# A change to a kernel

A Trainium2 kernel in Tile. Each change is traced through the code before it is run; then its result is given, and at the end why.

## The reference

~~~python
import numpy as np
import jax
import jax.numpy as jnp
def _softmax(x, axis=-1):
    return jax.nn.softmax(x, axis=axis)
def _gelu(x):
    return jax.nn.gelu(x, approximate=True)
def _silu(x):
    return jax.nn.silu(x)
def _sigmoid(x):
    return jax.nn.sigmoid(x)
def _layernorm(x, axis=-1, eps=1e-5):
    m = jnp.mean(x, axis=axis, keepdims=True)
    v = jnp.var(x, axis=axis, keepdims=True)
    return (x - m) / jnp.sqrt(v + eps)
def _scatter_add(tgt, idx, src, axis=0):
    return tgt.at[idx].add(src)
def _segment_sum(src, seg, n):
    return jax.ops.segment_sum(src, seg, n)
kernel_name = 'mk_adj_preln_d2_adj_512_f85b59'
def setup_inputs(seed: int = 0):
    np.random.seed(seed)
    _w = jnp.asarray
    def _rec_inputs():
        import jax
        import jax.numpy as jnp
        _gk = jax.random.key(seed)
        x = -0.0003929 + 0.9999 * jax.random.normal(jax.random.fold_in(_gk, 1), (128, 128, 512), jnp.float32)
        _w = (1.0 + jnp.arange(128, dtype=jnp.float32)) ** -0.5
        _w = _w / _w.mean()
        _pij = jnp.clip(0.0625 * _w[:, None] * _w[None, :], 0.0, 1.0)
        _a = jax.random.uniform(jax.random.fold_in(_gk, 2), (128, 128)) < _pij
        _a = jnp.logical_or(_a, jnp.swapaxes(_a, -1, -2))
        _a = jnp.logical_or(_a, jnp.eye(128, dtype=bool))
        _af = _a.astype(jnp.float32)
        _af = _af * jax.random.uniform(jax.random.fold_in(_gk, 3), (128, 128), jnp.float32, 0.05, 1)
        adj = _af
        return x, adj
    x, adj = _rec_inputs()
    def _L0_gnn_setup():
        import jax, jax.numpy as jnp
        import numpy as np
        B, N, F_IN, F_OUT = (16, 2048, 512, 512)
        key = jax.random.key(seed)
        k1, k2, k3 = jax.random.split(key, 3)
        x = jax.random.normal(k1, (B, N, F_IN), dtype=jnp.float32)
        adj = jax.random.uniform(k2, (N, N), dtype=jnp.float32)
        bound = np.sqrt(6.0 / F_OUT)
        weight = jax.random.uniform(k3, (F_IN, F_OUT), dtype=jnp.float32, minval=-bound, maxval=bound)
        bias = jnp.zeros((F_OUT,), dtype=jnp.float32)
        return {'x': x, 'adj': adj, 'weight': weight, 'bias': bias}
    _L0_gnn_all = _L0_gnn_setup()
    _L0_gnn_in = {k: v for k, v in _L0_gnn_all.items() if k in ('weight', 'bias', )}
    del _L0_gnn_all
    def _L1_gnn_setup():
        import jax, jax.numpy as jnp
        import numpy as np
        B, N, D, H = (4, 2048, 512, 8)
        HD = D // H
        key = jax.random.key(seed)
        ks = jax.random.split(key, 10)
        x = jax.random.normal(ks[0], (B, N, D), dtype=jnp.float32)
        adj = (jax.random.uniform(ks[1], (N, N)) < 0.1).astype(jnp.float32)
        s = 1.0 / np.sqrt(D)
        Wq = jax.random.normal(ks[2], (D, D), dtype=jnp.float32) * s
        Wk = jax.random.normal(ks[3], (D, D), dtype=jnp.float32) * s
        Wv = jax.random.normal(ks[4], (D, D), dtype=jnp.float32) * s
        Wo = jax.random.normal(ks[5], (D, D), dtype=jnp.float32) * s
        bq = jnp.zeros((D,), jnp.float32)
        bk = jnp.zeros((D,), jnp.float32)
        bv = jnp.zeros((D,), jnp.float32)
        bo = jnp.zeros((D,), jnp.float32)
        return {'x': x, 'adj': adj, 'Wq': Wq, 'bq': bq, 'Wk': Wk, 'bk': bk, 'Wv': Wv, 'bv': bv, 'Wo': Wo, 'bo': bo}
    _L1_gnn_all = _L1_gnn_setup()
    _L1_gnn_in = {k: v for k, v in _L1_gnn_all.items() if k in ('Wq', 'bq', 'Wk', 'bk', 'Wv', 'bv', 'Wo', 'bo', )}
    del _L1_gnn_all
    return {
        "x": x,
        "adj": adj,
        "L0_gnn_weight": _L0_gnn_in["weight"],
        "L0_gnn_bias": _L0_gnn_in["bias"],
        "L1_gnn_Wq": _L1_gnn_in["Wq"],
        "L1_gnn_bq": _L1_gnn_in["bq"],
        "L1_gnn_Wk": _L1_gnn_in["Wk"],
        "L1_gnn_bk": _L1_gnn_in["bk"],
        "L1_gnn_Wv": _L1_gnn_in["Wv"],
        "L1_gnn_bv": _L1_gnn_in["bv"],
        "L1_gnn_Wo": _L1_gnn_in["Wo"],
        "L1_gnn_bo": _L1_gnn_in["bo"],
    }
def reference(x, adj, L0_gnn_weight, L0_gnn_bias, L1_gnn_Wq, L1_gnn_bq, L1_gnn_Wk, L1_gnn_bk, L1_gnn_Wv, L1_gnn_bv, L1_gnn_Wo, L1_gnn_bo):
    import jax
    import jax.numpy as jnp
    def _L0_gnn_ref(x, adj, weight, bias):
        import jax, jax.numpy as jnp
        import numpy as np
        B, N, F_IN, F_OUT = (16, 2048, 512, 512)
        deg = adj.sum(axis=1)
        deg_inv_sqrt = jnp.where(deg > 0, jax.lax.rsqrt(deg), 0.0)
        norm_adj = adj * deg_inv_sqrt[:, None] * deg_inv_sqrt[None, :]
        support = jnp.einsum('bni,io->bno', x, weight)
        output = jnp.einsum('nm,bmo->bno', norm_adj, support)
        return output + bias
    def _L1_gnn_ref(x, adj, Wq, bq, Wk, bk, Wv, bv, Wo, bo):
        import jax, jax.numpy as jnp
        import numpy as np
        B, N, D, H = (4, 2048, 512, 8)
        HD = D // H
        b, n, d = x.shape
        q = (x @ Wq + bq).reshape(b, n, H, HD)
        k = (x @ Wk + bk).reshape(b, n, H, HD)
        v = (x @ Wv + bv).reshape(b, n, H, HD)
        scores = jnp.einsum('bqhd,bkhd->bhqk', q, k) / jnp.sqrt(jnp.float32(HD))
        scores = scores + (1.0 - adj)[None, None, :, :] * -1000000000.0
        attn = jax.nn.softmax(scores, axis=-1)
        out = jnp.einsum('bhqk,bkhd->bqhd', attn, v).reshape(b, n, d)
        return out @ Wo + bo
    h = jnp.maximum(_layernorm(x, axis=-1), 0.0)
    x = x + _L0_gnn_ref(h, adj, L0_gnn_weight, L0_gnn_bias)
    h = jnp.maximum(_layernorm(x, axis=-1), 0.0)
    x = x + _L1_gnn_ref(h, adj, L1_gnn_Wq, L1_gnn_bq, L1_gnn_Wk, L1_gnn_bk, L1_gnn_Wv, L1_gnn_bv, L1_gnn_Wo, L1_gnn_bo)
    return x
~~~

## The kernel

This version passes the check below.

~~~python
from contextlib import ExitStack
import concourse.bass as bass
import concourse.tile as tile
from concourse import mybir
from concourse.masks import make_identity
from concourse._compat import with_exitstack
F32 = mybir.dt.float32
U16 = mybir.dt.uint16
AF = mybir.ActivationFunctionType
ALU = mybir.AluOpType
AX = mybir.AxisListType
EPS = 1e-5
NEG = 1e9
A11, A12, S1, A22, S2, S3, S4 = range(7)
W11, T1, W21, T2, W22, T3, T4 = range(7)
P1, P5, P2, P6, P3, P7, P4 = PRODUCTS = (
    (A11, W11),
    (S1, T1),
    (A12, W21),
    (S2, T2),
    (S4, W22),
    (S3, T3),
    (A22, T4),
)
LEFT_AT = {A11: 0, A12: 4, S1: 11, A22: 18, S2: 25, S3: 29, S4: 33}
RIGHT_AT = {W11: 0, T1: 4, W21: 11, T2: 18, W22: 22, T3: 29, T4: 33}
SLOTS = 40
WINOGRAD_LEFT = ((4, 0, 1, True), (1, 1, 3, False), (5, 1, 0, True), (6, 2, 5, True))
WINOGRAD_RIGHT = ((4, 3, 1, True), (1, 1, 0, True), (5, 3, 1, True), (6, 2, 5, True))
PHASES = (((0, 0, 0), (3, 6, 1), (2, 2, 2), (1, 1, 3)), ((6, 3, 3), (5, 5, 0)), ((4, 4, 0),))
FIRST_LEFT = ((4, 0, 3, False), (5, 2, 3, True), (6, 1, 0, True), (2, 0, 2, False), (1, 1, 3, False))
FIRST_RIGHT = ((4, 0, 3, False), (5, 1, 3, True), (6, 2, 0, True), (1, 0, 1, False), (2, 2, 3, False))
SEVEN = ((3, 6, 0, 0), (0, 5, 0, 1), (2, 3, 0, 2), (1, 0, 0, 3), (4, 4, 1, 0), (5, 2, 1, 1), (6, 1, 1, 2))
def twice(t, at, n):
    return t[:, at[0] + n : at[1] + n + 1 : at[1] - at[0], :]
def combine_one(engine, t, at, step):
    out, x, y, minus = step
    engine.tensor_tensor(twice(t, at, out), twice(t, at, x), twice(t, at, y), ALU.subtract if minus else ALU.add)
def combine_within(engine, t, at, steps):
    for step in steps:
        combine_one(engine, t, at, step)
@with_exitstack
def kernel_body(
    ctx: ExitStack,
    tc: tile.TileContext,
    x: bass.AP,
    adj: bass.AP,
    w0: bass.AP,
    b0: bass.AP,
    wq: bass.AP,
    bq: bass.AP,
    wk: bass.AP,
    bk: bass.AP,
    wv: bass.AP,
    bv: bass.AP,
    wo: bass.AP,
    bo: bass.AP,
    out: bass.AP,
):
    nc = tc.nc
    B, N, D = x.shape
    P = 128
    H = 8
    HD = D // H
    NC = D // P
    GB = 4
    NG = B // GB
    SCALE = HD ** -0.5
    const = ctx.enter_context(tc.tile_pool(name="const", bufs=1))
    wp = ctx.enter_context(tc.tile_pool(name="wp", bufs=1))
    dp = ctx.enter_context(tc.tile_pool(name="dp", bufs=1, space=bass.MemoryType.DRAM))
    xp = ctx.enter_context(tc.tile_pool(name="xp", bufs=8))
    hp = ctx.enter_context(tc.tile_pool(name="hp", bufs=2))
    op = ctx.enter_context(tc.tile_pool(name="op", bufs=1))
    qp = ctx.enter_context(tc.tile_pool(name="qp", bufs=1))
    ap = ctx.enter_context(tc.tile_pool(name="ap", bufs=1))
    sp = ctx.enter_context(tc.tile_pool(name="sp", bufs=6))
    ps_c = ctx.enter_context(tc.tile_pool(name="ps_c", bufs=1, space=bass.MemoryType.PSUM))
    ps_t = ctx.enter_context(tc.tile_pool(name="ps_t", bufs=2, space=bass.MemoryType.PSUM))
    def small_bank(name):
        return ps_t.tile([P, 512], F32, tag="bank", name=name)
    bank = {k: ps_c.tile([P, 512], F32, tag=f"bank_{k}", name=f"bank_{k}") for k in ("a0", "a1", "d0", "d1", "b", "c")}
    turn = [0]
    att_buf = [ap.tile([P, H, P], F32, tag=f"att{b}", name=f"att{b}") for b in range(GB)]
    planes = ap.tile([P, H * P], F32, tag="planes", name="planes")
    planes_dram = [dp.tile([P, 2, H * P], U16, tag=f"planes_{b}", name=f"planes_{b}") for b in range(GB)]
    adj_sb, an = (att_buf[2][:, i, :] for i in range(2))
    bias_part, ones = planes[:, 0:D], planes[:, D : D + P]
    nc.sync.dma_start(adj_sb, adj)
    xts = {}
    def load_x(g, halves=(0, 1)):
        for half in halves:
            t = xts[g, half] = xp.tile([P, 2, D], F32, tag="xt", name=f"xt_{g}_{half}")
            b = g * GB + 2 * half
            nc.sync.dma_start(t, x[b : b + 2].rearrange("b n f -> n b f"))
    w_sb, w_dram = {}, {}
    w_buf = [wp.tile([P, SLOTS, P], F32, tag=f"w{i}", name=f"w{i}") for i in range(3)]
    class Weight:
        def __init__(self, t):
            self.t = t
        def blocks(self, k):
            return self.t[:, RIGHT_AT[k] : RIGHT_AT[k] + 4, :].rearrange("p (c r) f -> p c (r f)", c=2)
        def slot(self, k, n):
            return self.t[:, RIGHT_AT[k] + n, :]
    def blocks_in_dram(w):
        return w.rearrange("(k c p) (o f) -> k o p c f", p=P, c=2, f=256)
    def load_w(name, w, t):
        w_sb[name] = Weight(t)
        for k, row, column in ((W11, 0, 0), (W21, 1, 0), (T1, 0, 1), (W22, 1, 1)):
            nc.sync.dma_start(w_sb[name].blocks(k), blocks_in_dram(w)[row, column])
    def keep_w(name):
        w_dram[name] = dp.tile([P, SLOTS, P], F32, tag=f"w_{name}", name=f"wd_{name}")
        nc.sync.dma_start(w_dram[name], w_sb[name].t)
    reloads = []
    def next_buffer():
        reloads.append(None)
        return w_buf[(len(reloads) - 1) % 3]
    def reload_w(name):
        w_sb[name] = Weight(next_buffer())
        nc.sync.dma_start(w_sb[name].t, w_dram[name])
    def load_b(name, b):
        t = const.tile([P, D], F32, name=f"b_{name}")
        nc.sync.dma_start(t, b.partition_broadcast(P))
        return t
    xts[0, 0] = xp.tile([P, 2, D], F32, tag="xt", name="xt_0_0")
    for b in range(2):
        nc.sync.dma_start(xts[0, 0][:, b, :], x[b])
    load_w("0", w0, w_buf[0])
    load_x(0, (1,))
    b0_bc = load_b("0", b0)
    load_x(1)
    load_w("q", wq, w_buf[1])
    bqk = const.tile([P, 2, NC], F32, name="bqk")
    with nc.allow_non_contiguous_dma(reason="two bias vectors, once"):
        nc.sync.dma_start(bqk[:, 0, :], bq.rearrange("(c p) -> p c", p=P))
        nc.sync.dma_start(bqk[:, 1, :], bk.rearrange("(c p) -> p c", p=P))
    load_w("k", wk, w_buf[2])
    bo_bc = load_b("o", bo)
    bv_c = const.tile([P, NC], F32, name="bv_c")
    with nc.allow_non_contiguous_dma(reason="one bias vector, once"):
        nc.sync.dma_start(bv_c, bv.rearrange("(c p) -> p c", p=P))
    load_x(2)
    ident = const.tile([P, P], F32, name="ident")
    mhalf = const.tile([P, 2], F32, name="mhalf")
    ant = const.tile([P, N], F32, name="ant")
    msk = const.tile([P, N], F32, name="msk")
    warm = const.tile([P, 1], F32, name="warm")
    def constants():
        nc.vector.memset(mhalf, -0.5)
        nc.vector.memset(ones, 1.0)
        nc.scalar.activation(warm, mhalf[:, 0:1], AF.Exp)
        make_identity(nc, ident)
        deg = const.tile([P, 1], F32, name="deg")
        nc.vector.tensor_reduce(deg, adj_sb, AX.X, ALU.add)
        degc = const.tile([P, 1], F32, name="degc")
        nc.vector.tensor_scalar(degc, deg, 1.1754944e-38, None, ALU.max)
        dis = const.tile([P, 1], F32, name="dis")
        nc.gpsimd.tensor_tensor(dis, degc, mhalf[:, 0:1], ALU.pow)
        pos = const.tile([P, 1], F32, name="pos")
        nc.vector.tensor_scalar(pos, deg, 0.0, None, ALU.is_gt)
        nc.vector.tensor_scalar(msk, adj_sb, 1.0, NEG, ALU.subtract, ALU.mult)
        ln1(0, 0, (0,))
        ln1(0, 0, (1,))
        disz = const.tile([P, 1], F32, name="disz")
        nc.vector.tensor_tensor(disz, dis, pos, ALU.mult)
        nc.vector.tensor_scalar(an, adj_sb, disz, None, ALU.mult)
        gcn_norm(0, 0)
        gcn_norm(0, 1)
        spin(9)
        pt_an = small_bank("pt_an")
        nc.tensor.transpose(pt_an[:, :N], an, ident)
        nc.vector.tensor_scalar(ant, pt_an[:, :N], disz, None, ALU.mult)
    def combine_w(name, engine, steps=(0, 1, 2, 3)):
        t = w_sb[name].blocks
        for k in steps:
            out, x, y, f = (
                (T3, W22, T1, ALU.subtract),
                (T2, T3, W11, ALU.add),
                (T4, W21, T2, ALU.subtract),
                (T1, T1, W11, ALU.subtract),
            )[k]
            engine.tensor_tensor(t(out), t(x), t(y), f)
    INNER = [((T1, W22), step) for step in FIRST_RIGHT[:3]]
    INNER += [((W21, T4), WINOGRAD_RIGHT[0])]
    INNER += [((T1, W22), step) for step in FIRST_RIGHT[3:]]
    INNER += [((W21, T4), step) for step in WINOGRAD_RIGHT[1:]]
    def combine_inner(name, engine, steps=range(9)):
        for k in steps:
            pair, step = INNER[k]
            combine_one(engine, w_sb[name].t, tuple(RIGHT_AT[b] for b in pair), step)
    wo_rows = []
    def load_wo():
        for y in range(2):
            t = xp.tile([P, 2, D], F32, tag="xt", name=f"wo_{y}")
            nc.sync.dma_start(t, wo[y * 256 : (y + 1) * 256].rearrange("(c p) f -> p c f", p=P))
            wo_rows.extend((t[:, 0], t[:, 1]))
    def output_bias_part(c):
        part = bias_part
        if c == 0:
            nc.vector.tensor_scalar(part, wo_rows[0], bv_c[:, 0:1], None, ALU.mult)
        else:
            nc.vector.scalar_tensor_tensor(part, wo_rows[c], bv_c[:, c : c + 1], part, ALU.mult, ALU.add)
    def output_bias():
        pb = small_bank("pb")
        nc.tensor.matmul(pb, ones, bias_part, start=True, stop=True)
        nc.vector.tensor_tensor(bo_bc, pb, bo_bc, ALU.add)
    third = att_buf[3][:, 0:NC].rearrange("p c f -> p (c f)")
    class Norm:
        def __init__(self, src, name):
            self.src = src
            self.st = sp.tile([P, 2, 6], F32, tag="st", name=f"st_{name}")
            self.mv = sp.tile([P, 2, 2], F32, tag="mv", name=f"mv_{name}")
            self.ve = sp.tile([P, 2], F32, tag="ve", name=f"ve_{name}")
            self.rs = sp.tile([P, 2], F32, tag="rs", name=f"rs_{name}")
            self.nb = sp.tile([P, 2], F32, tag="nb", name=f"nb_{name}")
        def scale(self, js):
            c = slice(js[0], js[-1] + 1)
            for j in js:
                nc.vector.bn_stats(self.st[:, j, :], self.src[:, j, :])
                nc.vector.bn_aggr(self.mv[:, j, :], self.st[:, j, :])
            nc.vector.tensor_scalar(self.ve[:, c], self.mv[:, c, 1], EPS, None, ALU.add)
            nc.gpsimd.tensor_tensor(self.rs[:, c], self.ve[:, c], mhalf[:, c], ALU.pow)
            for j in js:
                nc.gpsimd.tensor_scalar(
                    self.nb[:, j : j + 1], self.mv[:, j, 0:1], self.rs[:, j : j + 1], -1.0, ALU.mult, ALU.mult
                )
    def normalised(src, j, norm, name, start=False):
        rs, nb = norm.rs, norm.nb
        if start:
            h = third
        else:
            h = hp.tile([P, D], F32, tag="h", name=name)
        nc.scalar.activation(h, src[:, j, :], AF.Relu, bias=nb[:, j : j + 1], scale=rs[:, j : j + 1])
        return h
    def add_bias(t, bias):
        nc.gpsimd.tensor_tensor(t, t, bias.unsqueeze(1).to_broadcast([P, t.shape[1], D]), ALU.add)
    class Operands:
        def __init__(self, name):
            self.t = op.tile([P, SLOTS, P], F32, tag=name, name=name)
        def blocks(self, i):
            return self.t[:, LEFT_AT[i] : LEFT_AT[i] + 4, :].rearrange("p (c j) n -> p c j n", c=2)
        def slot(self, i, n):
            return self.t[:, LEFT_AT[i] + n, :]
        def blocks_of(self, b):
            half, j = divmod(b, 2)
            x, y = ((A11, A12), (S1, A22))[half]
            step = LEFT_AT[y] - LEFT_AT[x]
            t = self.t[:, LEFT_AT[x] : LEFT_AT[x] + 2 * step, :].rearrange("p (y s) n -> p y s n", y=2)
            return t[:, :, j : j + 3 : 2, :]
        def combine(self, engine, inner=True, then=None, within=None):
            t, then, within = self.blocks, then or engine, within or engine
            engine.tensor_tensor(t(S3), t(A11), t(S1), ALU.subtract)
            engine.tensor_tensor(t(S1), t(S1), t(A22), ALU.add)
            then.tensor_tensor(t(S2), t(S1), t(A11), ALU.subtract)
            then.tensor_tensor(t(S4), t(A12), t(S2), ALU.subtract)
            if inner:
                combine_within(within, self.t, (LEFT_AT[S1], LEFT_AT[S4]), FIRST_LEFT)
                combine_within(within, self.t, (LEFT_AT[A12], LEFT_AT[A22]), WINOGRAD_LEFT)
    op_mix, op_norm, op_att = (Operands(f"op_{k}") for k in "aho")
    tail = []
    class Projection:
        def __init__(self, a, w, region, weights_stay, first=None, inner=True, whole=None):
            self.a, self.w, self.region, self.stay, self.first = a, w, region, weights_stay, first
            self.inner, self.whole = inner, whole if inner else None
        def matmul(self, out, left, right, start):
            lhsT, rhs = (right, left) if self.stay else (left, right)
            nc.tensor.matmul(out, lhsT, rhs, start=start, stop=True, skip_group_check=True)
        def product(self, out, product, fresh):
            i, k = product
            out = out.rearrange("p (r f) -> p r f", r=2)
            left, right = self.left.blocks(i), self.right.blocks(k)
            for c in range(2):
                for r in range(2):
                    start = fresh and c == 0 and r == 0
                    if self.stay:
                        self.matmul(out[:, r], left[:, c], right[:, c, r * P : (r + 1) * P], start)
                    else:
                        self.matmul(out[:, r], left[:, c, r, :], right[:, c, :], start)
        def seven(self, product, fresh):
            i, k = product
            for x, y, b, place in SEVEN:
                self.matmul(
                    bank[f"d{b}"][:, place * P : (place + 1) * P],
                    self.left.slot(i, x),
                    self.right.slot(k, y),
                    fresh and place == 0,
                )
        def phase(self, out, product, n):
            i, k = product
            for m, (x, y, place) in enumerate(PHASES[n]):
                self.matmul(
                    out[:, place * P : (place + 1) * P],
                    self.left.slot(i, x),
                    self.right.slot(k, y),
                    n == 0 and m == 0,
                )
        def cut(self, half, y):
            t = self.region(half, y)
            return t.rearrange("p r (j f) -> p j r f" if self.stay else "p j (r f) -> p j r f", f=P)
        def add(self, dst, src, f=ALU.add):
            nc.vector.tensor_tensor(dst, dst, src, f)
        @staticmethod
        def diagonal(dst):
            d0, d1 = dst[:, 0, 0, :], dst[:, 1, 1, :]
            return bass.AP(d0.tensor, d0.offset, [d0.ap[0], [d1.offset - d0.offset, 2], d0.ap[-1]])
        def read(self, half, y, src):
            t = self.region(half, y)
            nc.vector.tensor_tensor(t, src.rearrange("p (r f) -> p r f", r=2), t, ALU.add)
        def read_first(self, half, y, src):
            if self.first is None:
                self.read(half, y, src)
            else:
                self.first(self.region(half, y), src.rearrange("p (r f) -> p r f", r=2), y)
        def read_seven(self, half, y, part, first=False):
            dst = self.cut(half, y)
            diagonal = self.diagonal(dst)
            m = [bank[f"d{b}"].rearrange("p (s f) -> p s f", f=P) for b in range(2)]
            columns = m[0][:, 0:2].unsqueeze(2).to_broadcast([P, 2, 2, P])
            if part == 1:
                self.add(dst[:, 1, 0], m[0][:, 3])
                self.add(diagonal, m[1][:, 1:3])
                self.add(dst[:, 0, 1], m[0][:, 2])
                self.add(diagonal, m[0][:, 2:4], ALU.subtract)
                return
            if first and self.first is not None:
                self.first(dst.rearrange("p j r f -> p r j f"), columns, y)
            else:
                self.add(dst.rearrange("p j r f -> p r j f"), columns)
            self.add(diagonal, m[1][:, 0:1].to_broadcast([P, 2, P]))
        def read_phase(self, half, y, src, n):
            dst, m = self.cut(half, y), src.rearrange("p (s f) -> p s f", f=P)
            if n == 0:
                self.add(dst[:, :, 0], m[:, 0:2])
                self.add(self.diagonal(dst), m[:, 2:4])
            elif n == 1:
                self.add(dst[:, 0, 1], m[:, 3])
                self.add(dst[:, 0, 1], m[:, 0])
            else:
                self.add(dst[:, 1], m[:, 0:1].to_broadcast([P, 2, P]))
        def step(self, n):
            a, inner = bank[f"a{turn[0]}"], self.inner
            t, m = self.region(1, 0), bank["c"]
            left = tail.pop(0) if n in (1, 2) and tail else None
            if left:
                left[0]()
            if n == 0:
                self.left, self.right = self.a(), w_sb[self.w]
                self.product(a, P1, True)
                self.read_first(0, 0, a)
            elif n == 1:
                if inner:
                    self.seven(P5, True)
                else:
                    self.product(bank["d0"], P5, True)
            elif n == 2:
                if inner:
                    self.phase(bank["b"], P2, 0)
                else:
                    self.product(bank["b"], P2, True)
            elif n == 3:
                self.product(a, P6, False)
                self.read_first(0, 1, a)
            elif n == 4:
                if inner:
                    self.phase(bank["b"], P2, 1)
                    self.seven(P3, False)
                    self.read_phase(0, 0, bank["b"], 1)
                else:
                    self.product(bank["d0"], P3, False)
            elif n == 5 and self.whole:
                self.phase(m, P4, 0)
                self.product(a, P7, False)
                self.whole(t[:, 0, :], m[:, : 2 * P], 0)
                self.whole(t[:, 1, P:], m[:, 3 * P :], 1)
                self.add(t[:, 0, :P], m[:, 2 * P : 3 * P])
                self.add(t[:, 0, :], a[:, : 2 * P])
                self.add(t[:, 1, P:], a[:, 3 * P :])
                turn[0] = 1 - turn[0]
            elif n == 5:
                self.product(a, P7, False)
                reads = [lambda: self.read_first(1, 0, a), lambda: self.read(1, 1, a)]
                for f in reads if self.stay else reads[::-1]:
                    f()
                turn[0] = 1 - turn[0]
            elif self.whole:
                self.phase(m, P4, 1)
                self.phase(bank["b"], P2, 2)
                self.whole(t[:, 1, :P], m[:, 3 * P :], 1)
                self.add(t[:, 1, :P], m[:, :P])
                self.read_phase(0, 0, bank["b"], 2)
                a = bank[f"a{1 - turn[0]}"]
                self.add(t[:, 1, :P], a[:, 2 * P : 3 * P])
                self.read(1, 1, a)
            elif inner:
                self.phase(bank["b"], P2, 2)
                self.phase(bank["c"], P4, 0)
                self.read_phase(0, 0, bank["b"], 2)
                self.read_phase(1, 0, bank["c"], 0)
                for k in (1, 2):
                    tail.append(
                        (
                            lambda k=k: self.phase(bank["c"], P4, k),
                            lambda k=k: self.read_phase(1, 0, bank["c"], k),
                        )
                    )
            else:
                self.product(bank["c"], P4, True)
                self.read(1, 0, bank["c"])
            if left:
                left[1]()
            if n == 2:
                if inner:
                    self.read_phase(0, 0, bank["b"], 0)
                else:
                    self.read(0, 0, bank["b"])
        def rest(self, n):
            inner = self.inner
            if n == 1:
                if inner:
                    self.read_seven(1, 1, 0, True)
                else:
                    self.read_first(1, 1, bank["d0"])
            elif n == 2 and inner:
                self.read_seven(1, 1, 1)
            elif n == 4:
                if inner:
                    self.read_seven(0, 1, 0)
                    self.read_seven(0, 1, 1)
                else:
                    self.read(0, 1, bank["d0"])
        def last(self):
            self.phase(bank["c"], P4, 2)
            self.read_phase(1, 0, bank["c"], 2)
        def steps(self):
            steps = [[lambda n=n: self.step(n), lambda n=n: self.rest(n)] for n in range(7)]
            if self.whole:
                steps[6].append(self.last)
            return steps
    scale1, op_a, op_h, op_o = {}, {}, {}, {}
    hs = {}
    def ln1(g, half, js=(0, 1)):
        if (g, half) not in scale1:
            scale1[g, half] = Norm(xts[g, half], f"1_{g}_{half}")
        scale1[g, half].scale(js)
    def gcn_norm(g, b):
        half, j = divmod(b, 2)
        hs[g, b] = normalised(xts[g, half], j, scale1[g, half], f"h_{g}_{b}", g == 1 and b == 2)
    def gcn_mix(g, b):
        if b == 0:
            op_a[g] = op_att if g == 1 else op_mix
        h = hs.pop((g, b))
        pa = small_bank(f"pa_{g}_{b}")
        for c in range(NC):
            nc.tensor.matmul(pa[:, c * P : (c + 1) * P], h[:, c * P : (c + 1) * P], ant, start=True, stop=True)
        src = pa.rearrange("p (y c n) -> p y c n", y=2, c=2)
        if g == 1 and b < 2:
            nc.vector.tensor_copy(op_a[g].blocks_of(b), src)
        else:
            nc.scalar.copy(op_a[g].blocks_of(b), src)
    def gcn_operands(g):
        op_a[g].combine(nc.vector if g < 3 else nc.gpsimd, g > 1, within=nc.gpsimd)
    def gcn_residual(g, half, js=(0, 1)):
        add_bias(xts[g, half][:, js[0] : js[-1] + 1, :], b0_bc)
    def residual_projection(g, a, w, inner):
        def region(half, y):
            return xts[g, half][:, :, y * 256 : (y + 1) * 256]
        return Projection(a, w, region, False, None, inner).steps()
    def gcn_weight(g):
        return residual_projection(g, lambda: op_a[g], "0", g > 1)
    def gcn_weight_plain(b):
        half, j = divmod(b, 2)
        w = w_sb["0"].blocks
        out = bank[("d0", "d1", "b", "c")[b]]
        for y, rows in enumerate(((w(W11), w(W21)), (w(T1), w(W22)))):
            for c in range(NC):
                block = ((A11, A12), (S1, A22))[half][c // 2]
                nc.tensor.matmul(
                    out[:, y * 256 : (y + 1) * 256],
                    op_a[0].slot(block, 2 * (c % 2) + j),
                    rows[c // 2][:, c % 2, :],
                    start=(c == 0),
                    stop=(c == NC - 1),
                )
        t = xts[0, half][:, j, :]
        nc.vector.tensor_tensor(t, out, t, ALU.add)
    def spin(n):
        for _ in range(n):
            nc.tensor.matmul(bank["a1"][:, :P], ones, ones, start=True, stop=True)
    scale2 = {}
    def ln2(g, half, js=(0, 1)):
        if (g, half) not in scale2:
            scale2[g, half] = Norm(xts[g, half], f"2_{g}_{half}")
        scale2[g, half].scale(js)
    def norm_h(g, b):
        half, j = divmod(b, 2)
        hs[g, b] = normalised(xts[g, half], j, scale2[g, half], f"h2_{g}_{b}", g == 0 and b == 2)
    def transpose_h(g, b):
        if b == 0:
            op_h[g] = op_norm
        h2 = hs.pop((g, b))
        pt = small_bank(f"pt_{g}_{b}")
        for c in range(NC):
            nc.tensor.transpose(pt[:, c * P : (c + 1) * P], h2[:, c * P : (c + 1) * P], ident)
        nc.scalar.copy(op_h[g].blocks_of(b), pt.rearrange("p (y c n) -> p y c n", y=2, c=2))
    def attention_operands(g):
        op_h[g].combine(nc.vector if g < 2 else nc.gpsimd, g > 0, within=nc.gpsimd)
    def attention_residual(g, half):
        add_bias(xts[g, half], bo_bc)
    qs, ks, vs = {}, {}, {}
    def qk(g, i):
        nm, store = (("q", qs), ("k", ks))[i]
        def region(half, y):
            if g not in store:
                store[g] = qp.tile([P, NC, GB * P], F32, tag=nm, name=f"{nm}_{g}")
            return store[g][:, 2 * y : 2 * y + 2, half * 256 : (half + 1) * 256]
        def first(dst, src, y):
            for r in range(2):
                oc = 2 * y + r
                nc.scalar.activation(dst[:, r], src[:, r], AF.Identity, bias=bqk[:, i, oc : oc + 1], scale=1.0)
        def part(dst, src, r):
            nc.scalar.activation(dst, src, AF.Identity, bias=bqk[:, i, r : r + 1], scale=1.0)
        return Projection(lambda: op_h[g], nm, region, True, first, g > 0, part if i == 1 else None).steps()
    def values(g):
        def region(half, y):
            if g not in vs:
                vs[g] = qp.tile([P, GB, D], F32, tag="v", name=f"v_{g}")
            return vs[g][:, 2 * half : 2 * half + 2, y * 256 : (y + 1) * 256]
        def first(dst, src, y):
            nc.scalar.copy(dst, src)
        return Projection(lambda: op_h[g], "v", region, False, first, g > 0).steps()
    maxima, sums = {}, {}
    def scores(g, b):
        cols = slice(b * P, (b + 1) * P)
        if b == 3:
            pair = [small_bank(f"pss_{g}_{b}_{p}") for p in range(2)]
        else:
            pair = [bank[k] for k in (("b", f"a{1 - turn[0]}") if b == 1 else ("d0", "d1"))]
        pss = [t.rearrange("q (c k) -> q c k", c=NC) for t in pair]
        for c in range(NC):
            for p in range(2):
                rows = slice(p * HD, (p + 1) * HD)
                nc.tensor.matmul(pss[p][:, c, :], qs[g][rows, c, cols], ks[g][rows, c, cols], start=True, stop=True)
        for p in range(2):
            dst = att_buf[b][:, p * NC : (p + 1) * NC, :]
            if masked_apart(g, b):
                nc.scalar.activation(dst, pss[p], AF.Copy, scale=SCALE)
            else:
                mask = msk.unsqueeze(1).to_broadcast([P, NC, P])
                nc.vector.scalar_tensor_tensor(dst, pss[p], SCALE, mask, ALU.mult, ALU.add)
    def masked_apart(g, b):
        return b == 3 and g < NG - 1
    def add_mask(g, b):
        att = att_buf[b]
        nc.gpsimd.tensor_tensor(att, att, msk.unsqueeze(1).to_broadcast([P, H, P]), ALU.add)
    def row_max(g, b):
        nmx = maxima[g, b] = sp.tile([P, H], F32, tag="nmx", name=f"nmx_{g}_{b}")
        nc.vector.tensor_reduce(nmx, att_buf[b], AX.X, ALU.max, negate=True)
    def exponentials(g, b, first, last):
        att, nmx = att_buf[b], maxima[g, b]
        if first == 0:
            sums[g, b] = sp.tile([P, H], F32, tag="sm", name=f"sm_{g}_{b}")
        sm = sums[g, b]
        for h in range(first, last):
            nc.scalar.activation(
                att[:, h, :], att[:, h, :], AF.Exp, bias=nmx[:, h : h + 1], scale=1.0, accum_out=sm[:, h : h + 1]
            )
    def softmax_end(g, b):
        att = att_buf[b]
        rsm = sp.tile([P, H], F32, tag="rsm", name=f"rsm_{g}_{b}")
        nc.vector.reciprocal(rsm, sums.pop((g, b)))
        nc.gpsimd.tensor_tensor(att, att, rsm.unsqueeze(2).to_broadcast([P, H, P]), ALU.mult)
    def split_att(g, b):
        halves = att_buf[b].bitcast(U16).rearrange("q h (k z) -> q z (h k)", z=2)
        two = planes.bitcast(U16).rearrange("q (z j) -> q z j", z=2)
        nc.scalar.copy(two, halves)
        nc.sync.dma_start(planes_dram[b], two)
    def turn_att(g, b):
        nc.sync.dma_start_transpose(out=att_buf[b].bitcast(U16), in_=planes_dram[b].rearrange("q z j -> (q z) j"))
    def transpose_att(g, b):
        att = att_buf[b]
        for p in range(2):
            pt = small_bank(f"paT_{g}_{b}_{p}")
            for c in range(NC):
                nc.tensor.transpose(pt[:, c * P : (c + 1) * P], att[:, p * NC + c, :], ident)
            dst = att[:, p * NC : (p + 1) * NC, :].rearrange("k c q -> k (c q)")
            nc.scalar.copy(dst, pt)
    def attend(g, b):
        if b == 0:
            op_o[g] = op_mix if g == NG - 1 else op_att
        aT = att_buf[b]
        if b == 2 or b == 3:
            po = small_bank(f"po_{g}_{b}")
        else:
            po = bank["b" if b == 0 else f"a{1 - turn[0]}"]
        for c in range(NC):
            for p in range(2):
                h = 2 * c + p
                nc.tensor.matmul(
                    po[p * HD : (p + 1) * HD, c * P : (c + 1) * P],
                    vs[g][:, b, h * HD : (h + 1) * HD],
                    aT[:, p * NC + c, :],
                    start=True,
                    stop=True,
                )
        nc.scalar.copy(op_o[g].blocks_of(b), po.rearrange("p (y c n) -> p y c n", y=2, c=2))
    def output_operands(g):
        op_o[g].combine(nc.vector if g == NG - 1 else nc.gpsimd, g < NG - 1, nc.gpsimd)
    def attention_out(g):
        inner = g < NG - 1
        return residual_projection(g, lambda: op_o[g], "o" if inner else "o last", inner)
    def store_half(g, half, cols=slice(0, D)):
        b = g * GB + 2 * half
        nc.sync.dma_start(out[b : b + 2].rearrange("b n f -> n b f")[:, :, cols], xts[g, half][:, :, cols])
    plan = {}
    def at(slot, place, f, *args):
        plan.setdefault((slot, place), []).append((f, *args))
    for t in range(-1, NG + 1):
        last = t == NG - 1
        if 0 <= t - 1 < NG - 1:
            g = t - 1
            if last:
                at(t, "Q0b", row_max, g, 2)
                at(t, "Q2", exponentials, g, 2, 0, H // 2)
                at(t, "Q3", exponentials, g, 2, H // 2, H)
                at(t, "Q3b", softmax_end, g, 2)
                at(t, "K0b", row_max, g, 3)
                at(t, "K2", exponentials, g, 3, 0, H // 2)
                at(t, "K3", exponentials, g, 3, H // 2, H)
                at(t, "K3", transpose_att, g, 2)
                at(t, "K4", softmax_end, g, 3)
                at(t, "K6b", transpose_att, g, 3)
            else:
                at(t, "W2b", row_max, g, 2)
                at(t, "W4", exponentials, g, 2, 0, H // 2)
                at(t, "W5", exponentials, g, 2, H // 2, H)
                at(t, "W6", softmax_end, g, 2)
                at(t, "Q1b", split_att, g, 2)
                at(t, "Q4", turn_att, g, 2)
                at(t, "Q0b", row_max, g, 3)
                at(t, "Q2", exponentials, g, 3, 0, H // 2)
                at(t, "Q3", exponentials, g, 3, H // 2, H)
                at(t, "Q4", softmax_end, g, 3)
                at(t, "Q6b", split_att, g, 3)
                at(t, "K2", turn_att, g, 3)
            for b in range(GB):
                at(t, "V0", attend, g, b)
        if t == 0:
            at(0, "Q0b", ln2, 1, 0)
            at(0, "Q1b", ln2, 1, 1)
            at(0, "K6", norm_h, 1, 0)
            at(0, "K6", norm_h, 1, 1)
            at(1, "W0", transpose_h, 1, 0)
            at(1, "W0", norm_h, 1, 2)
            at(1, "W1", transpose_h, 1, 1)
            at(1, "W1", norm_h, 1, 3)
            at(1, "W2", transpose_h, 1, 2)
            at(1, "W3", transpose_h, 1, 3)
            at(1, "W3", attention_operands, 1)
            at(2, "W6", attention_residual, 1, 0)
            at(2, "W6", attention_residual, 1, 1)
        elif 1 <= t + 1 < NG and t >= 0:
            g = t + 1
            at(t, "V0", ln2, g, 0)
            at(t, "V0", ln2, g, 1)
            at(t, "V5b", norm_h, g, 0)
            at(t, "V6", norm_h, g, 1)
            at(t, "Y1", transpose_h, g, 0)
            at(t, "Y1", norm_h, g, 2)
            at(t, "Y2", transpose_h, g, 1)
            at(t, "Y2", norm_h, g, 3)
            at(t, "Y3", transpose_h, g, 2)
            at(t, "Y4", transpose_h, g, 3)
            at(t, "Y5", attention_operands, g)
            at(t + 1, "W6", attention_residual, g, 0)
            at(t + 1, "W6", attention_residual, g, 1)
        if 1 < t <= NG:
            at(t, "Y3" if t == NG else "Q3" if last else "W3", store_half, t - 2, 1)
        if 3 <= t + 2 < NG:
            at(t, "W0", load_x, t + 2, (0,))
            at(t, "W4" if t > 1 else "W0", load_x, t + 2, (1,))
        if 2 <= t + 2 < NG:
            g = t + 2
            at(t, "Q3b", ln1, g, 0)
            at(t, "Q6b", ln1, g, 1)
            places = (("Q6b", "K1"), ("K0b", "K2"), ("K1b", "K3"), ("K2b", "K5"))
            for b, (norm, mix) in enumerate(places):
                at(t, norm, gcn_norm, g, b)
                at(t, mix, gcn_mix, g, b)
            at(t, "K5" if t > 0 else "V1b", gcn_operands, g)
            at(t, "Y1" if t > 0 else "K3", gcn_residual, g, 0)
            at(t, "Y2" if t > 0 else "K3", gcn_residual, g, 1)
        if 0 <= t < NG:
            g = t
            for b in (0, 1, 3, 2):
                at(t, "V0", scores, g, b)
            if t > 0:
                at(t, "V0", output_operands, t - 1)
            at(t, "V3b", row_max, g, 0)
            at(t, "V3b", exponentials, g, 0, 0, H // 2)
            at(t, "V4b", exponentials, g, 0, H // 2, H)
            at(t, "V6", softmax_end, g, 0)
            if last:
                at(t, "V5b", row_max, g, 1)
                at(t, "V5b", exponentials, g, 1, 0, H // 2)
                at(t, "V6", exponentials, g, 1, H // 2, H)
                at(t, "Y1b", softmax_end, g, 1)
                at(t, "Y2", transpose_att, g, 0)
                at(t, "Y4", transpose_att, g, 1)
            else:
                if t > 0:
                    at(t, "Y3b", row_max, g, 1)
                    at(t, "Y4", exponentials, g, 1, 0, H // 2)
                    at(t, "Y5b", exponentials, g, 1, H // 2, H)
                    at(t + 1, "W0", softmax_end, g, 1)
                    if t + 1 == NG - 1:
                        at(t + 1, "K0", transpose_att, g, 1)
                else:
                    at(t, "V4b", row_max, g, 1)
                    at(t, "V5b", exponentials, g, 1, 0, H // 2)
                    at(t, "V6", exponentials, g, 1, H // 2, H)
                    at(t + 1, "W1b", softmax_end, g, 1)
                at(t, "Y2b", split_att, g, 0)
                at(t, "Y6", turn_att, g, 0)
                if t + 1 < NG - 1:
                    at(t + 1, "W3b", split_att, g, 1)
                    at(t + 1, "Q0", turn_att, g, 1)
                at(*((t, "Y4") if t > 0 else (1, "W6")), add_mask, g, 3)
        if last:
            g = t
            at(t, "Y0", row_max, g, 2)
            at(t + 1, "W0", combine_w, "o last", nc.gpsimd)
            at(t, "Y1", exponentials, g, 2, 0, H)
            at(t, "Y1b", row_max, g, 3)
            at(t, "Y2b", softmax_end, g, 2)
            at(t, "Y3", exponentials, g, 3, 0, H)
            at(t, "Y4b", softmax_end, g, 3)
            at(t, "Y6", transpose_att, g, 2)
            at(t + 1, "W0", transpose_att, g, 3)
            for b in range(GB):
                at(t + 1, "W0", attend, g, b)
            at(t + 1, "W0", output_operands, g)
            at(t + 1, "Y4", store_half, g, 0, slice(0, 256))
            at(t + 1, "Y5", store_half, g, 0, slice(256, 512))
            at(t + 1, "Y6", store_half, g, 1, slice(256, 512))
    uses = ["v", "o"]
    for t in range(2, NG + 1):
        uses += ["0"] if t + 1 < NG else []
        uses += ["q", "k", "v"] if t < NG else []
        uses += ["o" if t < NG else "o last"]
    uses = iter(uses)
    def prefetch():
        for name in uses:
            if name == "o last":
                load_w(name, wo, next_buffer())
            else:
                reload_w(name)
            return
    def block(t, kind, g, dense_of):
        dense = dense_of(g) if 0 <= g < NG else None
        for n in range(7):
            for place, part in ((f"{kind}{n}", 0), (f"{kind}{n}b", 1), (f"{kind}{n}c", 2)):
                for f, *args in plan.get((t, place), ()):
                    f(*args)
                if dense is not None and part < len(dense[n]):
                    if n == 3 and part == 0 and t > 0 and (t, kind) != (1, "W"):
                        prefetch()
                    dense[n][part]()
    def prologue():
        constants()
        spin(5)
        gcn_mix(0, 0)
        gcn_mix(0, 1)
        ln1(0, 1)
        combine_w("0", nc.vector, (0, 1, 2))
        gcn_residual(0, 0, (0,))
        gcn_norm(0, 2)
        gcn_weight_plain(0)
        gcn_residual(0, 0, (1,))
        gcn_mix(0, 2)
        gcn_norm(0, 3)
        ln1(1, 0)
        ln1(1, 1)
        gcn_weight_plain(1)
        gcn_residual(0, 1)
        gcn_mix(0, 3)
        gcn_norm(1, 0)
        gcn_norm(1, 1)
        gcn_weight_plain(2)
        gcn_mix(1, 0)
        gcn_norm(1, 2)
        gcn_mix(1, 1)
        gcn_norm(1, 3)
        for b in (2, 3):
            gcn_mix(1, b)
        for half in range(2):
            gcn_residual(1, half)
        ln2(0, 0)
        gcn_operands(1)
        gcn_weight_plain(3)
        combine_w("0", nc.vector, (3,))
        ln2(0, 1)
        for n, product in enumerate(gcn_weight(1)):
            if n == 1:
                norm_h(0, 0)
                norm_h(0, 1)
            elif n == 2:
                transpose_h(0, 0)
                norm_h(0, 2)
            elif n == 3:
                transpose_h(0, 1)
                norm_h(0, 3)
                combine_w("q", nc.gpsimd)
            elif n == 4:
                transpose_h(0, 2)
            elif n == 5:
                transpose_h(0, 3)
                attention_operands(0)
            product[0]()
            product[1]()
        load_w("v", wv, op_att.t)
        load_wo()
        for n in range(4):
            at(0, f"Q{n}b", combine_w, "k", nc.vector, (n,))
            at(0, f"K{n}b", combine_w, "v", nc.vector, (n,))
            at(0, f"K{n + 2}", output_bias_part, n)
        at(0, "Q0", combine_inner, "0", nc.gpsimd)
        at(0, "Q2", keep_w, "0")
        at(0, "K0", combine_inner, "q", nc.gpsimd)
        at(0, "K2", keep_w, "q")
        at(1, "W0", combine_inner, "v", nc.gpsimd)
        at(1, "W2", keep_w, "v")
        at(1, "W3", load_w, "o", wo, op_att.t)
        at(0, "V0", combine_inner, "k", nc.gpsimd)
        at(0, "V2", keep_w, "k")
        at(1, "Q3b", combine_w, "o", nc.gpsimd)
        at(1, "K0", combine_inner, "o", nc.gpsimd)
        at(1, "K0", keep_w, "o")
        at(0, "V1", output_bias)
        at(1, "K1", attention_residual, 0, 0)
        at(1, "K5", attention_residual, 0, 1)
    with tc.manual_schedule(
        engines={
            mybir.EngineType.PE,
            mybir.EngineType.DVE,
            mybir.EngineType.Activation,
            mybir.EngineType.Pool,
            mybir.EngineType.SP,
        }
    ):
        prologue()
        for t in range(NG + 1):
            if t > 0:
                block(t, "W", t + 1, gcn_weight)
            if t < NG:
                block(t, "Q", t, lambda g: qk(g, 0))
                block(t, "K", t, lambda g: qk(g, 1))
                block(t, "V", t, values)
            block(t, "Y", t - 1, attention_out)
            if 0 < t < NG:
                store_half(t - 1, 0)
            elif t == NG:
                store_half(t - 1, 1, slice(0, 256))
_INS = [
    "x",
    "adj",
    "L0_gnn_weight",
    "L0_gnn_bias",
    "L1_gnn_Wq",
    "L1_gnn_bq",
    "L1_gnn_Wk",
    "L1_gnn_bk",
    "L1_gnn_Wv",
    "L1_gnn_bv",
    "L1_gnn_Wo",
    "L1_gnn_bo",
]
_OUTS = [((128, 128, 512), "float32")]
def kernel(**inputs):
    import numpy as _np
    import concourse.bacc as _bacc
    import concourse.tile as _tile
    from concourse import mybir as _mybir
    from concourse.bass_utils import run_bass_kernel_spmd as _run
    nc = _bacc.Bacc("TRN2", target_bir_lowering=False, num_devices=1)
    arrays, args = {}, []
    for name in _INS:
        a = _np.ascontiguousarray(inputs[name])
        arrays[f"in_{name}_dram"] = a
        args.append(nc.dram_tensor(f"in_{name}_dram", a.shape, _mybir.dt.from_np(a.dtype), kind="ExternalInput").ap())
    for i, (shape, dtype) in enumerate(_OUTS):
        dt = _mybir.dt.from_np(_np.dtype(dtype))
        args.append(nc.dram_tensor(f"out_{i}_dram", shape, dt, kind="ExternalOutput").ap())
    with _tile.TileContext(nc) as tc:
        kernel_body(tc, *args)
    r = _run(nc, [arrays], core_ids=[0])
    got = tuple(r.results[0][f"out_{i}_dram"] for i in range(len(_OUTS)))
    return got[0]
~~~

## The check

Each version is built for the chip and then run in the instruction-level simulator with its race detector on. The run must end, and the outputs must be finite and agree with the reference within bounds. A version can fail by a data race, a semaphore race, a deadlock, NaN or inf, wrong values, a read of memory that it has not written, or a refusal by the build. The simulator fills memory that was never written with NaN and refuses most reads of bytes that still belong to an earlier tile. Tile gives a tile its slot at its first write; tiles of one tag take their slots in the order in which the code first writes them, while other ready work may be reordered; a deadlock over slots is found when the kernel is built.

## Change 1, to the kernel above

~~~diff
--- before.py
+++ after.py
@@ -618,30 +618,20 @@
         last = t == NG - 1
         if 0 <= t - 1 < NG - 1:
             g = t - 1
-            if last:
-                at(t, "Q0b", row_max, g, 2)
-                at(t, "Q2", exponentials, g, 2, 0, H // 2)
-                at(t, "Q3", exponentials, g, 2, H // 2, H)
-                at(t, "Q3b", softmax_end, g, 2)
-                at(t, "K0b", row_max, g, 3)
-                at(t, "K2", exponentials, g, 3, 0, H // 2)
-                at(t, "K3", exponentials, g, 3, H // 2, H)
-                at(t, "K3", transpose_att, g, 2)
-                at(t, "K4", softmax_end, g, 3)
-                at(t, "K6b", transpose_att, g, 3)
-            else:
-                at(t, "W2b", row_max, g, 2)
-                at(t, "W4", exponentials, g, 2, 0, H // 2)
-                at(t, "W5", exponentials, g, 2, H // 2, H)
-                at(t, "W6", softmax_end, g, 2)
-                at(t, "Q1b", split_att, g, 2)
-                at(t, "Q4", turn_att, g, 2)
-                at(t, "Q0b", row_max, g, 3)
-                at(t, "Q2", exponentials, g, 3, 0, H // 2)
-                at(t, "Q3", exponentials, g, 3, H // 2, H)
-                at(t, "Q4", softmax_end, g, 3)
-                at(t, "Q6b", split_att, g, 3)
-                at(t, "K2", turn_att, g, 3)
+            at(t, "W0b", row_max, g, 2)
+            at(t, "W1b", split_att, g, 1)
+            at(t, "W2", exponentials, g, 2, 0, H // 2)
+            at(t, "W3", exponentials, g, 2, H // 2, H)
+            at(t, "W4b", row_max, g, 3)
+            at(t, "W4b", softmax_end, g, 2)
+            at(t, "W5", exponentials, g, 3, 0, H // 2)
+            at(t, "W5", turn_att, g, 1)
+            at(t, "W6", exponentials, g, 3, H // 2, H)
+            at(t, "Q0b", softmax_end, g, 3)
+            at(t, "Q3b", split_att, g, 2)
+            at(t, "Q5b", split_att, g, 3)
+            at(t, "Q5", turn_att, g, 2)
+            at(t, "K1", turn_att, g, 3)
             for b in range(GB):
                 at(t, "V0", attend, g, b)
         if t == 0:
@@ -671,8 +661,8 @@
             at(t, "Y3", transpose_h, g, 2)
             at(t, "Y4", transpose_h, g, 3)
             at(t, "Y5", attention_operands, g)
-            at(t + 1, "W6", attention_residual, g, 0)
-            at(t + 1, "W6", attention_residual, g, 1)
+            at(t + 1, "Q3", attention_residual, g, 0)
+            at(t + 1, "Q4", attention_residual, g, 1)
         if 1 < t <= NG:
             at(t, "Y3" if t == NG else "Q3" if last else "W3", store_half, t - 2, 1)
         if 3 <= t + 2 < NG:
@@ -680,13 +670,13 @@
             at(t, "W4" if t > 1 else "W0", load_x, t + 2, (1,))
         if 2 <= t + 2 < NG:
             g = t + 2
-            at(t, "Q3b", ln1, g, 0)
-            at(t, "Q6b", ln1, g, 1)
-            places = (("Q6b", "K1"), ("K0b", "K2"), ("K1b", "K3"), ("K2b", "K5"))
+            at(t, "Q0b", ln1, g, 0)
+            at(t, "Q2b", ln1, g, 1)
+            places = (("Q1b", "Q3"), ("Q2", "Q4"), ("Q4b", "Q6"), ("Q5", "K1"))
             for b, (norm, mix) in enumerate(places):
                 at(t, norm, gcn_norm, g, b)
                 at(t, mix, gcn_mix, g, b)
-            at(t, "K5" if t > 0 else "V1b", gcn_operands, g)
+            at(t, "K1" if t > 0 else "V1b", gcn_operands, g)
             at(t, "Y1" if t > 0 else "K3", gcn_residual, g, 0)
             at(t, "Y2" if t > 0 else "K3", gcn_residual, g, 1)
         if 0 <= t < NG:
@@ -708,23 +698,18 @@
                 at(t, "Y4", transpose_att, g, 1)
             else:
                 if t > 0:
-                    at(t, "Y3b", row_max, g, 1)
-                    at(t, "Y4", exponentials, g, 1, 0, H // 2)
-                    at(t, "Y5b", exponentials, g, 1, H // 2, H)
-                    at(t + 1, "W0", softmax_end, g, 1)
-                    if t + 1 == NG - 1:
-                        at(t + 1, "K0", transpose_att, g, 1)
+                    at(t, "V6b", row_max, g, 1)
+                    at(t, "Y1", exponentials, g, 1, 0, H // 2)
+                    at(t, "Y2", exponentials, g, 1, H // 2, H)
+                    at(t, "Y4", softmax_end, g, 1)
                 else:
                     at(t, "V4b", row_max, g, 1)
                     at(t, "V5b", exponentials, g, 1, 0, H // 2)
                     at(t, "V6", exponentials, g, 1, H // 2, H)
                     at(t + 1, "W1b", softmax_end, g, 1)
-                at(t, "Y2b", split_att, g, 0)
+                at(t, "Y3b", split_att, g, 0)
                 at(t, "Y6", turn_att, g, 0)
-                if t + 1 < NG - 1:
-                    at(t + 1, "W3b", split_att, g, 1)
-                    at(t + 1, "Q0", turn_att, g, 1)
-                at(*((t, "Y4") if t > 0 else (1, "W6")), add_mask, g, 3)
+                at(*((t, "Y3") if t > 0 else (1, "W0")), add_mask, g, 3)
         if last:
             g = t
             at(t, "Y0", row_max, g, 2)
~~~

### Trace

**1. Hunks, in order.**
- Hunk 1 gives every slot t=1..31 one schedule for group g=t-1: row_max, exponentials, softmax_end, split_att and turn_att on `att_buf[1..3]`, `planes`, `planes_dram`, tags nmx/sm/rsm. The `last` branch with `transpose_att` goes.
- Hunk 2 moves `attention_residual` of group t+1 from (t+1,W6) to (t+1,Q3)/(t+1,Q4), touching `xts`.
- Hunk 3 moves ln1, gcn_norm and gcn_mix of group t+2 earlier (tags st..nb, h, bank; buffer `op_mix`), and gcn_operands to K1 for t>0.
- Hunk 4 moves softmax of batch 1 into V6b..Y4, split of batch 0 to Y3b and add_mask to Y3 or (1,W0). It drops the old split, turn and transpose of batch 1.

**2. Hunk 1, batch 1: is it normalised before it is split?**
In slot 1, both `softmax_end(0,1)` and `split_att(0,1)` sit at (1,"W1b"). `plan.setdefault(...).append` keeps append order. The former is appended in loop trip t=0 (`at(t + 1, "W1b", softmax_end, g, 1)`), the latter in trip t=1, so softmax_end comes first.
In slot 16, g=15: row_max at (15,V6b), exponentials at (15,Y1) and (15,Y2), softmax_end at (15,Y4), then split at (16,W1b) and turn at (16,W5).
In slot 31, g=30: trip t=30 is not `last`, so it follows the same path. The old `transpose_att` at K0 is removed, which leaves exactly one transpose.

**3. Batches 2 and 3.**
Scores are written at V0 of slot g. For batch 2, slot g+1 has row_max W0b, exponentials W2 and W3, softmax_end W4b, split Q3b, turn Q5.
For batch 3: row_max W4b, exponentials W5 and W6, softmax_end Q0b, split Q5b, turn K1.
`sums.pop` at W4b finds the entry made at W2, and the one at Q0b finds the entry of W5. All four turns precede `attend` at V0.
Is batch 3 masked before its maximum? add_mask for g=0 is at (1,W0) and for g>0 at (g,Y3); row_max is at (g+1,W4b). For g=31, `masked_apart` is false, and the mask is applied in scores. Each group is masked exactly once.

**4. `planes` and `planes_dram`.**
One `planes` tile carries four splits per group: Y3b (batch 0), W1b, Q3b, Q5b. Each split writes planes and then issues its DMA out. The next ACT write is a tracked write after read, for which Tile generates the wait.
The turn of batch 2 is at Q5, part 0, which runs before Q5b. It reads `planes_dram[2]`, a separate tile from `planes_dram[3]`.
In slot 0, planes also holds `bias_part` and `ones`. Their last use is `output_bias` at (0,V1), and the first split is at (0,Y3b).
All transposing DMAs issue from `nc.sync`. The Trainium skill's DMA page warns about two transposing streams in flight, and here there is only one stream.

**5. Does attend of the same group meet fresh scores?**
At (t,V0) the attend entries are appended earlier in trip t than the scores entries. `att_buf[b]` is therefore read for g=t-1 before it is overwritten. For t=31 the turned buffers of group 30 are read, then scores(31) overwrites them. Group 31 keeps its own transpose path, with row_max at V5b and softmax_end at Y1b, unchanged.

**6. Hunk 2: does any reader of `xts[g]` still need it without bo?**
For g=2, ln2 is at (1,V0) and the last `norm_h` is at (1,Y2). The bias is added at (2,Q3) and (2,Q4), and attention_out(2) accumulates at (3,Y).
The deferred tail of gcn_weight(2) runs at (1,Q1) and (1,Q2), earlier still. For g=31 the adds fall at (31,Q3) and (31,Q4), before Y of slot 32. `store_half(29,1)` at (31,Q3) uses another tile. The sum is unchanged.

**7. Hunk 3: does gcn_mix overwrite `op_mix` while the previous group still reads it?**
Slot t's W block projects group t+1 from op_mix. At step 6, `tail.append` defers `self.phase(bank["c"], P4, k)` for k=1,2, where P4=(A22,T4). These read A22 of op_mix, popped by `if n in (1, 2) and tail` in Q1 and Q2.
The first mix is now at Q3, which writes A11/A12. Batches 2 and 3, which write S1/A22, come at Q6 and K1. All follow the Q2 read in program order.
In slot 1, op_a[2] is consumed by W in the same way. In slot 0, op_a[0] was consumed by gcn_weight_plain in the prologue, and op_a[1] is op_att.
At (t,K1), the loop appends `gcn_mix(g,3)` before `gcn_operands`, so the combine sees all four batches. For t=0 the combine stays at V1b. The last trip is t=29, g=31, and slot 30's W and tail then read it. op_mix is next written at slot 32 as op_o[31].

**8. Norm order and slots.**
ln1 half 0 is at Q0b, with gcn_norm b0 at Q1b and b1 at Q2. ln1 half 1 is at Q2b, with b2 at Q4b and b3 at Q5. Each norm has its statistics.
Tag h has 2 slots: b0 and b1 are allocated, mixes at Q3 and Q4 release them, b2 and b3 are allocated at Q4b and Q5, and mixes at Q6 and K1 release them. The next h is norm_h at K6 (slot 0) or V5b. In slot 1 the h2 tiles are consumed by W3, before Q1b. No allocation waits on a later instruction, so no cycle over slots arises.
Norm tags have 6 slots. Slot 0 holds ln2(1,·) and ln1(2,·), at most four live; ln2(1,·) ends at (1,W1), before ln1(3,·) at (1,Q0b). nmx, sm and rsm have at most three live.

**9. Is x present and unbiased?**
`xts[2]` is loaded in the prologue. For t=1, load_x(3) is at W0 (both halves). For t>1 half 1 loads at W4, after `store_half(t-2,1)` at W3. Q0b and Q2b come later. gcn_residual adds b0 at K3 in slot 0, otherwise at Y1 and Y2, and the last gcn_norm is at Q5. h is therefore taken from the raw x.

**10. PSUM.**
Moved mixes take `small_bank`, two slots, each evacuated within its call. They stay apart from the banks a, b, c and d held by projections. At V0, scores uses `b`, d0, d1 and `a{1-turn}` as before. The dropped `transpose_att` calls hold nothing that another step expects.

**11. Weights in operand buffers.**
op_att holds "v" until keep_w at (1,W2), then "o" until (1,K0). Neither moved mix (op_mix for g≥2) nor any split touches it. `att_buf[2]` (adj) and `third` in `att_buf[3]` are last used in the prologue.

**12. Weighing.**
Every moved call keeps its producer before it and its consumer after it, including the same-place ties at (1,W1b) and (t,K1). The riskiest new access is gcn_mix at Q3 into op_mix. It is closed by `left = tail.pop(0) if n in (1, 2) and tail else None`, which drains the old reads by Q2. The forecast is that the version passes.

Verdict before the run: it passes the check (chance of passing: 93 in 100).

### Result

The version passed the check.

## Why change 1 passed

A near version produced NaN or inf:

~~~text
NonfiniteError: rsm_0_3_960 has 65536 nonfinite elements, 50%
~~~

From that version to this one:

~~~diff
--- before.py
+++ after.py
@@ -629,8 +629,8 @@
             at(t, "W6", exponentials, g, 3, H // 2, H)
             at(t, "Q0b", softmax_end, g, 3)
-            at(t, "Q1b", split_att, g, 2)
-            at(t, "Q4", split_att, g, 3)
+            at(t, "Q3b", split_att, g, 2)
+            at(t, "Q5b", split_att, g, 3)
             at(t, "Q5", turn_att, g, 2)
-            at(t, "K0", turn_att, g, 3)
+            at(t, "K1", turn_att, g, 3)
             for b in range(GB):
                 at(t, "V0", attend, g, b)
@@ -662,6 +662,6 @@
             at(t, "Y4", transpose_h, g, 3)
             at(t, "Y5", attention_operands, g)
-            at(t + 1, "W6", attention_residual, g, 0)
-            at(t + 1, "W6", attention_residual, g, 1)
+            at(t + 1, "Q3", attention_residual, g, 0)
+            at(t + 1, "Q4", attention_residual, g, 1)
         if 1 < t <= NG:
             at(t, "Y3" if t == NG else "Q3" if last else "W3", store_half, t - 2, 1)
@@ -710,5 +710,5 @@
                 at(t, "Y3b", split_att, g, 0)
                 at(t, "Y6", turn_att, g, 0)
-                at(*((t, "Y4") if t > 0 else (1, "W6")), add_mask, g, 3)
+                at(*((t, "Y3") if t > 0 else (1, "W0")), add_mask, g, 3)
         if last:
             g = t
~~~

The tightest order is the softmax of batch 3 in group 0. `masked_apart(0, 3)` is true, so `scores` leaves those scores unmasked and `add_mask` must act before the maximum. The change moves `row_max` for batch 3 to "W4b" and its exponentials to "W5" and "W6". `at(*((t, "Y3") if t > 0 else (1, "W0")), add_mask, g, 3)` keeps the mask ahead. In the passing kernel, "W6" was safe because `row_max` stood at "Q0b".

The near version kept (1, "W6"). There the maximum is unmasked and heads 0 to 3 are already exponentiated. `add_mask`, appended one trip earlier, then runs before the second exponentials. Every `adj` value is below 1, so `msk` is hugely negative even on edges. Against an unmasked maximum, heads 4 to 7 all underflow to 0, their sums are 0, and `reciprocal` gives inf. That fits the message: `rsm.unsqueeze(2).to_broadcast([P, H, P])` has 131072 elements, and 4 of 8 heads make 65536, 50%. Groups above 0 had "Y4", already before the next slot's "W4b". The moves of the splits, turns and residual are not needed to explain the message. The rule is code order plus `msk` arithmetic.

On a chip. No chip run of this version is shown, and a pass in the simulator leaves that open.

The trace in hindsight. The forecast was right. Step 3 decided it: it placed `add_mask` at (1, "W0") and (g, "Y3") against `row_max` at (g+1, "W4b"), which is exactly the order the near version broke. Step 12 ranked the early `gcn_mix` into `op_mix` as the riskiest access, while the near version failed at the mask; the pass supports the closing argument of step 7 too. The result settles the doubts on `planes` reuse, on the slots of tag h, and on the removed `transpose_att` for group 30.

To carry over. When a schedule table moves a softmax's maximum or exponentials earlier, check for each group, the first with its own special place above all, that the separate mask addition still comes before the maximum, including the append order within one place.
